# A change to a kernel

A Trainium2 kernel in raw Bass. Each change is traced through the code before it is run; then its result is given, and at the end why.

## The inputs

From the reference program:

~~~python
kernel_name = 'mk_decoder_postln_d1_seqx_r8_ef5c97'
~~~

The reference program's inputs, by name, type and shape:

~~~text
x: float32 [32, 128, 128]
ctx_1024: float32 [32, 77, 128]
L0_attn_in_proj_w: float32 [772, 128]
L0_attn_conv_w: float32 [512, 1, 4]
L0_attn_conv_b: float32 [512]
L0_attn_norm_w: float32 [256]
L0_attn_out_proj_w: float32 [128, 256]
L0_attn_dt_bias: float32 [4]
L0_attn_A_log: float32 [4]
L0_attn_D_param: float32 [4]
L0_xattn_Wq: float32 [128, 128]
L0_xattn_bq: float32 [128]
L0_xattn_Wk: float32 [128, 128]
L0_xattn_bk: float32 [128]
L0_xattn_Wv: float32 [128, 128]
L0_xattn_bv: float32 [128]
L0_ffn_keys: float32 [16, 128]
L0_ffn_w1: float32 [16, 512, 128]
L0_ffn_b1: float32 [16, 512]
L0_ffn_w2: float32 [16, 128, 512]
L0_ffn_b2: float32 [16, 128]
L0_ffn_rw: float32 [16, 128]
L0_ffn_rb: float32 [16]
~~~

## The kernel

This version passes the check below. Parts that the changes do not touch are left out, as marked.

~~~python
from contextlib import ExitStack
import numpy as np
import concourse.bass as bass
from concourse import mybir
F32 = mybir.dt.float32
F32R = mybir.dt.float32r
F16 = mybir.dt.float16
BF16 = mybir.dt.bfloat16
I32 = mybir.dt.int32
U32 = mybir.dt.uint32
ALU = mybir.AluOpType
ACT = mybir.ActivationFunctionType
AX_X = mybir.AxisListType.X
P = 128
SEQS, L, D = 32, 128, 128
TOKENS = SEQS * L
LC = 77
HEADS, HD = 4, 64
INNER = HEADS * HD
CONV = INNER + 2 * P
TAPS = 4
E, TOPK, FF = 16, 4, 512
NF = FF // P
EPS = 1e-5
GT = 4
GROUPS = SEQS // GT
# ... lines 27 to 38 stand in the diff
SKIP_DST = 1 << 20
NORM_FACT = float(1.0 / np.sqrt(np.float32(D)))
N_CONST = 21
N_WEIGHTS = 21
N_SCALED = 9
N_PLAN = 16
def decoder_layer(nc, x, xT, ctxT, in_wT, conv_w, conv_b, norm_w, out_wT, dt_bias, a_log, d_param,
                  wq, bq, wk, bk, wv, bv, keysT, w1T, b1T, w2T, b2, rwT, rb, out):
    with ExitStack() as ctx:
        def sb(name, shape, dt=F32):
            return ctx.enter_context(nc.sbuf_tensor(name, shape, dt))
        def bank(name):
            return ctx.enter_context(nc.psum_tensor(name, [P, 512], F32))
        sems = {}
        def sem(name):
            if name not in sems:
                sems[name] = ctx.enter_context(nc.semaphore(name))
            return sems[name]
        def wait(eng, name, count):
            if not (isinstance(count, int) and count <= 0):
                eng.wait_ge(sem(name), count)
        def wait_load(eng, name, g, p):
            if p is None:
                wait(eng, name, 16 * g + 16)
            else:
                wait(eng, name, 8 * (g - p) + 16)
        rows_dram = nc.dram_tensor("rows_dram", [E * REGION + STEP, ROW_W], F32).ap()
        parts_dram = nc.dram_tensor("parts_dram", [TOPK * TOKENS, D], F32).ap()
        x2_dram = nc.dram_tensor("x2_dram", [SEQS, L, D], F32).ap()
        ident = sb("ident", [P, P])
        ident16 = sb("ident16", [P, P], F16)
        causal = sb("causal", [P, P])
        after = sb("after", [P, P], F32R)
        before16 = sb("before16", [P, P], BF16)
        ones16 = sb("ones16", [P, P], BF16)
        ones = sb("ones", [P, P])
        unscale16 = sb("unscale16", [2, P], F16)
# ... lines 76 to 82 stand in the diff
        eps4 = sb("eps4", [P, GT])
        pad_rows = sb("pad_rows", [P, HALVES, ROW_W])
        conv_hi = sb("conv_hi", [P, TAPS, CONV], F32R)
        conv_lo = sb("conv_lo", [P, TAPS, CONV], F32R)
        z_hi = sb("z_hi", [P, INNER], F32R)
        z_lo = sb("z_lo", [P, INNER], F32R)
        convb = sb("convb", [P, 4])
        convb_half = sb("convb_half", [P, 4])
        out_wn = sb("out_wn", [P, 2, D])
        normw = sb("normw", [P, 2])
        dcol = sb("dcol", [P, 2])
        d_diag = sb("d_diag", [P, 2, P])
        dtb = sb("dtb", [P, HEADS])
        alog = sb("alog", [P, HEADS])
        a_exp = sb("a_exp", [P, HEADS])
        wq_s = sb("wq_s", [P, D])
        wk_s = sb("wk_s", [P, D])
        wv_n = sb("wv_n", [P, D])
        bq_s = sb("bq_s", [P, 1])
        bk_s = sb("bk_s", [P, 1])
        bv_n = sb("bv_n", [P, D])
# ... lines 104 to 116 left out
        used = {"at": 0}
        def take(*shape):
            n = int(np.prod(shape))
            v = arena[:, used["at"]:used["at"] + n]
            used["at"] += n
            assert used["at"] <= ARENA, used["at"]
            if len(shape) == 2:
                v = v.rearrange("p (a b) -> p a b", b=shape[1])
            if len(shape) == 3:
                v = v.rearrange("p (a b c) -> p a b c", b=shape[1], c=shape[2])
            return v
        in_w = take(CONV + INNER + HEADS)
        conv_wb = take(TAPS, CONV)
        conv_f = take(TAPS, CONV)
        z_half = take(INNER)
        xT_all = take(SEQS, L)
        dtw = take(8, SEQS * HEADS)
        after_f = take(P)
        before_f = take(P)
        out_w = take(2, D)
        wv_s = take(D)
        bv_s = take(D)
        b2_lo = xT_all[0:1, E:E + E // 2, :].rearrange("p e d -> p (e d)").bitcast(F16)
        b2_stage = xT_all[0:1, 0:E, :].rearrange("p e d -> p (e d)")
        used["at"] = 0
        x_tok = [take(GT, D) for _ in range(2)]
        ctx_s = [take(GT, LC + 1) for _ in range(2)]
        th = [take(GTOK) for _ in range(2)]
        xbc = take(4, GTOK)
        z_gate = take(GT, INNER)
        xdt = take(GT, INNER)
        cb_masked = take(GT, L)
        decay = [take(HEADS, L) for _ in range(2)]
        gatedT = take(GT, 2, P)
        res1 = take(GT, D)
        x1 = [take(GT, D) for _ in range(2)]
        junk = take(INNER)
        kT_s = take(GT, LC)
        used["at"] = 0
        xg = [take(HALVES, ROW_W) for _ in range(ROWS_RING)]
# ... lines 157 to 163 stand in the diff
        parts = [take(TOPK, GT * D) for _ in range(2)]
        total = [take(GT, D) for _ in range(2)]
        y_out = [take(GT, D) for _ in range(2)]
        dta = sb("dta", [P, 3, SEQS * HEADS])
        dta_g = [sb(f"dta_g{p}", [P, 3, GT * HEADS]) for p in range(2)]
        xT_g = [sb(f"xT_g{p}", [P, GT, L]) for p in range(2)]
        x_hi = [sb(f"x_hi{p}", [P, GT, PADT], F32R) for p in range(2)]
        x_lo = [sb(f"x_lo{p}", [P, GT, PADT], F32R) for p in range(2)]
        adt_hi = sb("adt_hi", [P, 2 * HEADS, L], F32R)
        adt_lo = sb("adt_lo", [P, 2 * HEADS, L], F32R)
        x1T_s = sb("x1T_s", [P, GTOK])
        qT_s = sb("qT_s", [P, GTOK])
        v_s = sb("v_s", [P, GT, D])
        prob = sb("prob", [P, GT, LC])
        probT = sb("probT", [P, GT, L])
        res2 = sb("res2", [P, GT, D])
        x2 = [sb(f"x2_{p}", [P, GT, D]) for p in range(2)]
        x2T_s = sb("x2T_s", [P, GTOK])
        rows = [sb(f"rows{p}", [P, GT, TOPK, ROW_W]) for p in range(2)]
        w1_stage = [sb(f"w1_stage{p}", [P, FF]) for p in range(2)]
        ss = sb("ss", [P, GT])
# ... lines 185 to 206 left out
        cnt = sb("cnt", [1, E])
        n_steps = sb("n_steps", [1, E])
        last_step = sb("last_step", [1, E])
        step_ef = sb("step_ef", [1, STEPS])
        steps_before = sb("steps_before", [1, STEPS])
        row_f = sb("row_f", [1, STEPS])
        step_row = sb("step_row", [1, STEPS], I32)
        step_e = sb("step_e", [1, STEPS], I32)
# ... lines 215 to 217 left out
        turn_ps = [banks[p][:, 0:STEP].bitcast(F16).rearrange("p (a b) -> p a b", a=2) for p in range(2)]
# ... lines 219 to 239 left out
        def group_loop(eng, parts_of, schedule=SCHEDULE):
            def iteration(g, p):
                for part, lag in schedule:
                    if part not in parts_of or isinstance(g, int) and not 0 <= g - lag < GROUPS:
# ... lines 244 to 253 left out
        def _(sp):
            for q in range(4):
                n = SEQS // 4
                sp.dma_start(xT_all[:, n * q:n * q + n, :],
                             xT[:, n * L * q:n * L * (q + 1)].rearrange("d (s l) -> d s l", l=L)
                             ).then_inc(sem("xT_loaded"), 16)
            def load_x(g, p):
                wait(sp, "x_lo", g - 1)
                sp.dma_start(xT_g[p][:, :, :], xT3[:, bass.ds(GT * g, GT), :]).then_inc(sem(f"xT_loaded{p}"), 16)
                wait(sp, "res1", GT * (g - 1))
                sp.dma_start(x_tok[p], x[bass.ds(GT * g, GT), :, :].rearrange("s l d -> l s d")
                             ).then_inc(sem(f"x_loaded{p}"), 16)
            def load_ctx(g, p):
                wait(sp, "v_proj", g - 1)
                wait(sp, "k_proj", g - 1)
                sp.dma_start(ctx_s[p][:, :, 0:LC],
                             ctxT[:, bass.ds(GT * g, GT), :]).then_inc(sem(f"ctx_loaded{p}"), 16)
            def load_w1(c, p):
                for n in range(2):
                    wait(sp, "w1_low", 2 * c + n - 1)
                    sp.dma_start(w1_stage[n][:, :], w1T[:, bass.ds(2 * c + n, 1), :].rearrange("d e f -> d (e f)")
                                 ).then_inc(sem(f"w1_loaded{n}"), 16)
            sp.wait_ge(sem("dt_proj"), 1)
            sp.dma_start(b2_stage, b2).then_inc(sem("b2_loaded"), 16)
            xT3 = xT.rearrange("d (s l) -> d s l", l=L)
            sp.wait_ge(sem("conv_low"), 1)
            sp.wait_ge(sem("z_low"), 1)
            sp.wait_ge(sem("dt_split"), 3)
            sp.wait_ge(sem("b2_low"), 1)
            sp.dma_start(b2_16[1:2, :, :].rearrange("p e d -> p (e d)"), b2_lo).then_inc(sem("b2_split"), 16)
            sp.wait_ge(sem("b2_split"), 16)
            sp.wait_ge(sem("masks"), 2)
            sp.wait_ge(sem("scaled"), N_SCALED)
            group_loop(sp, {"load_x": load_x, "load_w1": load_w1, "load_ctx": load_ctx})
            sp.wait_ge(sem("plan"), N_PLAN)
            for p in range(2):
                sp.wait_ge(sem(f"rows_sent{p}"), 16 * GT * TOPK * GROUPS // 2 + 16)
            with sp.Fori(0, E) as e:
                at = sp.value_load(pad_at[0:1, bass.ds(e, 1)], min_val=0, max_val=E * REGION - STEP)
                sp.dma_start(rows_dram[bass.ds(at, STEP), :].rearrange("(i p) w -> p i w", p=P),
                             pad_rows[:, :, :]).then_inc(sem("padded"), 16)
            sp.wait_ge(sem("padded"), 16 * E)
            def load_rows(j, b):
                at = sp.value_load(step_row[0:1, bass.ds(j, 1)], min_val=0, max_val=E * REGION)
                sp.dma_start(xg[b], rows_dram[bass.ds(at, STEP), :].rearrange("(i p) w -> p i w", p=P)
                             ).then_inc(sem(f"xg_loaded{b}"), 16)
            for b in range(ROWS_RING):
                load_rows(b, b)
            with sp.Fori(1, STEPS // ROWS_RING) as i:
                for b in range(ROWS_RING):
                    sp.wait_ge(sem(f"parts_sent{b % Y_RING}"), 32 * (ROWS_RING // Y_RING * (i - 1) + b // Y_RING + 1))
                    load_rows(ROWS_RING * i + b, b)
            for q in range(Y_RING):
                sp.wait_ge(sem(f"parts_sent{q}"), 32 * (STEPS // Y_RING))
            for p in range(2):
                sp.wait_ge(sem(f"x2_stored{p}"), 16 * (GROUPS // 2))
            parts_v = parts_dram.rearrange("(k n p) d -> p k n d", k=TOPK, p=P)
            def load_parts(i):
                for p in range(2):
                    wait(sp, f"normed{p}", i)
                    sp.dma_start(x2_back[p], x2_dram[bass.ds(GT * (2 * i + p), GT), :, :].rearrange("s l d -> l s d")
                                 ).then_inc(sem(f"parts_loaded{p}"), 16)
                    for k in range(TOPK):
                        sp.dma_start(parts[p][:, k, :].rearrange("p (t d) -> p t d", d=D),
                                     parts_v[:, k, bass.ds(GT * (2 * i + p), GT), :]
                                     ).then_inc(sem(f"parts_loaded{p}"), 16)
            load_parts(0)
            with sp.Fori(1, GROUPS // 2) as i:
                load_parts(i)
            for p in range(2):
                sp.wait_ge(sem(f"stored{p}"), 16 * (GROUPS // 2))
        @block.gpsimd
        def _(pool):
            pool.memset(ident[:, :], 0.0).then_inc(sem("const0"), 1)
            pool.memset(ident16[:, :], 0.0).then_inc(sem("const0"), 1)
            pool.memset(ones[:, :], 1.0).then_inc(sem("const0"), 1)
            pool.memset(pad_rows[:, :, :], 0.0).then_inc(sem("const0"), 1)
            pool.memset(upto[:, :, :], 1.0).then_inc(sem("const0"), 1)
            c = sem("constants")
            pool.memset(ones16[:, :], 1.0).then_inc(c, 1)
            pool.memset(unscale16[:, :], 1.0 / W_SCALE).then_inc(c, 1)
            pool.memset(minus_half[:, :], -0.5).then_inc(c, 1)
            pool.memset(eps4[:, :], EPS).then_inc(c, 1)
            pool.memset(carry16[1][:, :], 0.0).then_inc(c, 1)
            for p in range(2):
                pool.memset(x_hi[p][:, :, :].bitcast(F32), 0.0).then_inc(c, 1)
                pool.memset(x_lo[p][:, :, :].bitcast(F32), 0.0).then_inc(c, 1)
            pool.iota(iota_e[:, :], [[1, E]], base=0, channel_multiplier=0,
                      allow_small_or_imprecise_dtypes=True).then_inc(c, 1)
            pool.iota(region_of[:, :], [[REGION, E]], base=0, channel_multiplier=0,
# ... lines 344 to 350 stand in the diff
            pool.wait_ge(sem("const0"), 5)
            for m in (ident, ident16):
                pool.affine_select(out=m[:, :], in_=m[:, :], compare_op=ALU.not_equal, fill=1.0, base=0,
                                   pattern=[[-1, P]], channel_multiplier=1).then_inc(c, 1)
            pool.affine_select(out=causal[:, :], in_=ones[:, :], compare_op=ALU.is_ge, fill=0.0, base=0,
                               pattern=[[1, P]], channel_multiplier=-1).then_inc(c, 1)
            pool.affine_select(out=after_f, in_=ones[:, :], compare_op=ALU.is_gt, fill=0.0, base=0,
                               pattern=[[-1, P]], channel_multiplier=1).then_inc(c, 1)
            pool.affine_select(out=before_f, in_=ones[:, :], compare_op=ALU.is_gt, fill=0.0, base=0,
                               pattern=[[1, P]], channel_multiplier=-1).then_inc(c, 1)
            pool.affine_select(out=upto[:, :, :], in_=upto[:, :, :], compare_op=ALU.is_ge, fill=0.0, base=0,
                               pattern=[[1, E], [-1, E]], channel_multiplier=0).then_inc(c, 1)
            pool.iota(pad_rows[:, :, DST_COL:DST_COL + 1].bitcast(I32), [[0, HALVES]], base=SKIP_DST,
                      channel_multiplier=0).then_inc(c, 1)
            def gate():
                pool.sem_inc(sem("pool_gate"), 1)
            def split_x(g, p):
                wait(pool, "x_hi", g + 1)
                wait(pool, "z_proj", 2 * (g - 1))
                pool.tensor_tensor(x_lo[p][:, :, OFF:OFF + L], xT_g[p][:, :, :],
                                   x_hi[p][:, :, OFF:OFF + L].bitcast(F32), ALU.subtract
                                   ).then_inc(sem("x_lo"), 1)
            def spread_adt(g, p, h):
                wait(pool, "dta_g", g + 1)
                wait(pool, "seg", GT * g + 2 * h)
                gate()
                for n, dst in ((1, adt_hi), (2, adt_lo)):
                    col = dta_g[p][:, n, 2 * HEADS * h:2 * HEADS * (h + 1)]
                    pool.affine_select(out=dst[:, :, :], in_=col.unsqueeze(2).to_broadcast([P, 2 * HEADS, L]),
                                       compare_op=ALU.is_ge, fill=0.0, base=0,
                                       pattern=[[0, 2 * HEADS], [1, L]], channel_multiplier=-1
                                       ).then_inc(sem("adt"), 1)
            def inv_sqrt(n, src, name_in, count, name_out, done_count):
                wait(pool, name_in, count)
                pool.tensor_tensor(var_e[n][:, :], src, eps4[:, :], ALU.add).then_inc(sem(name_out + "_e"), 1)
# ... lines 386 to 393 stand in the diff
            def norm_a(g, p):
                inv_sqrt(0, mv[0][:, :, 1], "mv0", g + 1, "rstd0", g + 1)
            def norm_b(b, p):
                inv_sqrt(1, mv[1][:, :, 1], "mv1", b + 1, "rstd1", b + 1)
            def send_rows(c_, p, t):
                wait(pool, "pos", c_ + 1)
                wait(pool, "row_copies", c_ + 1)
                wait(pool, "row_w", c_ + 1)
                wait(pool, "row_dst", c_ + 1)
                gate()
                for k in range(TOPK):
                    n = TOPK * t + k
                    pool.indirect_dma_start(rows_dram, bass.IndirectOffsetOnAxis(ap=pos[p][:, n:n + 1], axis=0),
                                            rows[p][:, t, k, :], None).then_inc(sem(f"rows_sent{p}"), 16)
            def rows_of(t):
                return lambda c_, p: send_rows(c_, p, t)
            group_loop(pool, {"split_x": split_x, "adt0": lambda g, p: spread_adt(g, p, 0),
                              "adt1": lambda g, p: spread_adt(g, p, 1), "norm_y": norm_y, "norm_a": norm_a,
                              "norm_b": norm_b} | {f"send{t}": rows_of(t) for t in range(GT)}, POOL_SCHEDULE)
            limit = pool.to_reg(TOPK * TOKENS - 1)
            def send_parts(j, b):
                pool.wait_ge(sem("y_scaled"), HALVES * (j + 1))
                gate()
                for i in range(HALVES):
                    dst = xg[b][:, i, DST_COL:DST_COL + 1].bitcast(U32)
                    pool.indirect_dma_start(parts_dram, bass.IndirectOffsetOnAxis(ap=dst, axis=0),
                                            y_s[b % Y_RING][:, i, :], None, bounds_check=limit, oob_is_err=False
                                            ).then_inc(sem(f"parts_sent{b % Y_RING}"), 16)
            with pool.Fori(0, STEPS // ROWS_RING) as i:
                for b in range(ROWS_RING):
                    send_parts(ROWS_RING * i + b, b)
# ... lines 425 to 429 left out
        def _(act):
# ... lines 431 to 540 left out
            def row_high(c, p):
# ... lines 542 to 545 left out
                act.dma_start(x2_dram[bass.ds(GT * c, GT), :, :].rearrange("s l d -> l s d"), x2[p][:, :, :]
                              ).then_inc(sem(f"x2_stored{p}"), 16)
            def w1_high(c, p):
                for n in range(2):
                    wait_load(act, f"w1_loaded{n}", c, None)
                    act.activation(w1_hi[:, bass.ds(2 * c + n, 1), :, :].rearrange("p e f m -> p (e f m)"),
                                   w1_stage[n][:, :], ACT.Copy, scale=W_SCALE).then_inc(sem("w1_high"), 1)
            def top_exp(c, p):
# ... lines 554 to 557 left out
                act.activation(rows[p][:, :, 1:TOPK, 0:D],
                               rows[p][:, :, 0:1, 0:D].to_broadcast([P, GT, TOPK - 1, D]), ACT.Copy
# ... lines 560 to 565 left out
            def gelus(j, p, b):
                ex = act.value_load(step_e[0:1, bass.ds(j, 1)], min_val=0, max_val=E - 1)
                wait(act, "down", j - 1)
                for f in range(NF):
                    act.wait_ge(sem("up"), 2 * j + f // 2 + 1)
                    hb = banks[2 + 2 * p + f // 2]
                    act.activation(hid[p][:, f, :], hb[:, (f % 2) * STEP:(f % 2 + 1) * STEP], ACT.Gelu,
                                   bias=b1_s[:, bass.ds(ex, 1), f:f + 1].rearrange("p e f -> p (e f)"),
# ... lines 574 to 577 left out
            with act.Fori(1, STEPS // 2) as i:
                for p in range(2):
                    gelus(2 * i + p, p, 0)
            with act.Fori(0, GROUPS // 2) as i:
                for p in range(2):
                    act.wait_ge(sem(f"normed{p}"), i + 1)
                    act.dma_start(out[bass.ds(GT * (2 * i + p), GT), :, :].rearrange("s l d -> l s d"), y_out[p]
                                  ).then_inc(sem(f"stored{p}"), 16)
        @block.vector
        def _(dve):
# ... lines 588 to 593 left out
            v.tensor_tensor(dt3[:, 0, :, :], dtv, dtb[:, :].unsqueeze(1).to_broadcast([P, SEQS, HEADS]), ALU.add
# ... lines 595 to 600 left out
            v.scalar_tensor_tensor(conv_f, conv_wb, 0.5, in_w[:, INNER:INNER + CONV].unsqueeze(1).to_broadcast(
                [P, TAPS, CONV]), ALU.mult, ALU.mult).then_inc(sem("conv_full"), 1)
            dve.wait_ge(sem("dt_exp"), 1)
            v.tensor_scalar(dtw[:, 3, :], dtw[:, 2, :], 1.0, None, ALU.add).then_inc(sem("dt_onep"), 1)
            v.tensor_scalar(z_half, in_w[:, 0:INNER], 0.5, None, ALU.mult).then_inc(sem("z_full"), 1)
            dve.wait_ge(sem("dt_onep"), 1)
            v.tensor_scalar(dtw[:, 5, :], dtw[:, 3, :], -1.0, None, ALU.add).then_inc(sem("dt_log"), 1)
# ... lines 608 to 619 left out
            v.tensor_tensor(dtw[:, 7, :], dtw[:, 5, :], dtw[:, 6, :], ALU.add).then_inc(sem("dt_log"), 1)
            dve.wait_ge(sem("dt_log"), 7)
            v.scalar_tensor_tensor(dta[:, 0, :], dtw[:, 0, :], 0.0, dtw[:, 7, :], ALU.max, ALU.add
# ... lines 623 to 625 left out
            v.scalar_tensor_tensor(dt3[:, 1, :, :], dta[:, 0, :].rearrange("p (s h) -> p s h", h=HEADS), -1.0,
                                   a_exp[:, :].unsqueeze(1).to_broadcast([P, SEQS, HEADS]), ALU.mult, ALU.mult
# ... lines 628 to 645 left out
            v.scalar_tensor_tensor(route_w[:, :], keys_s[:, :], 2.0, rw_s[:, :], ALU.mult, ALU.add).then_inc(s, 1)
# ... lines 647 to 655 left out
            def group_dt(g, p):
                wait(dve, "adt", 4 * (g - 1))
                v.tensor_copy(dta_g[p][:, :, :], dta[:, :, bass.ds(GT * HEADS * g, GT * HEADS)]
                              ).then_inc(sem("dta_g"), 1)
            def silu(c):
                def run(g, p):
                    wait(dve, "conv_tanh", 4 * g + c + 1)
                    v.scalar_tensor_tensor(xbc[:, c, :], th[c % 2], 1.0, xbc[:, c, :], ALU.add, ALU.mult
                                           ).then_inc(sem("xbc"), 1)
                return run
            def z_gates(h):
                def run(g, p):
                    wait(dve, "z_tanh", 2 * g + h + 1)
                    zz = z_gate[:, 2 * h:2 * h + 2, :].rearrange("p t n -> p (t n)")
                    v.scalar_tensor_tensor(zz, zz, 1.0, front[h][:, :], ALU.add, ALU.mult
                                           ).then_inc(sem("z_gate"), 1)
                return run
            def times_dt(g, p):
                wait(dve, "dta_g", g + 1)
                wait(dve, "y", GT * g)
                for h in range(2):
                    wait(dve, "x_turned", 2 * g + h + 1)
                    dtc = dta_g[p][:, 0, 2 * HEADS * h:2 * HEADS * (h + 1)]
                    v.tensor_tensor(xdt[:, 2 * h:2 * h + 2, :].rearrange("p t (h n) -> p (t h) n", n=HD),
                                    front[h][:, :].rearrange("p (a n) -> p a n", n=HD),
                                    dtc.unsqueeze(2).to_broadcast([P, 2 * HEADS, HD]), ALU.mult
                                    ).then_inc(sem("xdt"), 1)
            def mask_cb(g, p):
                wait(dve, "cb", g + 1)
                v.tensor_tensor(cb_masked, mids[0][:, :].rearrange("p (t l) -> p t l", t=GT),
                                causal[:, :].unsqueeze(1).to_broadcast([P, GT, L]), ALU.mult
                                ).then_inc(sem("cb_masked"), 1)
            def mix(t):
                def run(g, p):
                    wait(dve, "cb_masked", g + 1)
                    wait(dve, "decay", GT * g + t + 1)
                    v.tensor_tensor(decay[t % 2], decay[t % 2],
                                    cb_masked[:, t:t + 1, :].to_broadcast([P, HEADS, L]), ALU.mult
# ... lines 694 to 719 left out
            def residual1(g, p):
# ... lines 721 to 723 left out
                for t in range(GT):
                    v.scalar_tensor_tensor(res1[:, t, :], mids[1][:, t * D:(t + 1) * D], rstd[2][:, t:t + 1],
                                           x_tok[p][:, t, :], ALU.mult, ALU.add).then_inc(sem("res1"), 1)
# ... lines 727 to 731 left out
            def v_out(b, p):
                wait(dve, "v_proj", b + 1)
                wait(dve, "attended", b)
                v.tensor_tensor(v_s[0:LC, :, :], late[0][0:LC, :].rearrange("p (t d) -> p t d", t=GT),
                                bv_n[0:LC, :].unsqueeze(1).to_broadcast([LC, GT, D]), ALU.add
                                ).then_inc(sem("v"), 1)
            def row_max(b, p):
                wait(dve, "scores", b + 1)
                wait(dve, "prob", GT * b)
                v.tensor_reduce(neg_max[:, :], late[0][:, 0:GT * LC].rearrange("p (t l) -> p t l", t=GT),
                                AX_X, ALU.max, negate=True).then_inc(sem("neg_max"), 1)
            def residual2(b, p):
# ... lines 744 to 749 left out
                for t in range(GT):
                    v.scalar_tensor_tensor(res2[:, t, :], late[0][:, t * D:(t + 1) * D], prob_rsum[:, t:t + 1],
                                           x1[p][:, t, :], ALU.mult, ALU.add).then_inc(sem("res2"), 1)
                moments(1, b, res2, "res2")
            def norm1(b, p):
                if not isinstance(b, int) or b >= 2:
# ... lines 756 to 760 left out
            def w1_low(c, p):
                for n in range(2):
                    wait(dve, "w1_high", 2 * c + n + 1)
                    hi = w1_hi[:, bass.ds(2 * c + n, 1), :, :].rearrange("p e f m -> p (e f m)")
                    lo = w1_lo[:, bass.ds(2 * c + n, 1), :, :].rearrange("p e f m -> p (e f m)")
                    v.scalar_tensor_tensor(lo, w1_stage[n][:, :], W_SCALE, hi, ALU.mult, ALU.subtract
                                           ).then_inc(sem("w1_low"), 1)
            def top_experts(c, p):
                wait(dve, "logits", c + 1)
                v.tensor_tensor(logit[:, :, :], late[1][:, 0:GT * E].rearrange("p (t e) -> p t e", t=GT),
                                route_b[:, :].unsqueeze(1).to_broadcast([P, GT, E]), ALU.add
# ... lines 772 to 786 left out
                v.tensor_tensor(d4[:, :, :], top8[:, :, 0:TOPK], top8[:, :, 0:1].to_broadcast([P, GT, TOPK]),
                                ALU.subtract).then_inc(sem("top_diff"), 1)
            def chosen(c, p):
# ... lines 790 to 792 left out
                v.tensor_scalar(rows[p][:, :, :, DST_COL].bitcast(U32),
                                dst_of[p][:, :].rearrange("p (t k) -> p t k", k=TOPK), 0.0, None, ALU.add
                                ).then_inc(sem("row_dst"), 1)
                v.tensor_scalar(dst_of[1 - p][:, :], dst_of[p][:, :], float(GTOK), None, ALU.add
                                ).then_inc(sem("dst_next"), 1)
                wait(dve, "idx_f", c + 1)
                v.tensor_tensor(onehot[:, :, :],
                                idx_f[:, :, :].rearrange("p t k -> p (t k)").unsqueeze(2).to_broadcast(
                                    [P, GT * TOPK, E]),
                                iota_e[:, :].unsqueeze(1).to_broadcast([P, GT * TOPK, E]), ALU.is_equal
# ... lines 803 to 805 left out
                with nc.allow_low_precision(reason="zeros and ones"):
                    v.tensor_reduce(picked[:, :, :], onehot[:, :, :].rearrange("p (t k) e -> p t e k", t=GT),
                                    AX_X, ALU.add).then_inc(sem("picked"), 1)
            def weights(c, p):
                wait(dve, "top_exp", c + 1)
                v.tensor_reduce(s4[:, :], e4[:, :, :], AX_X, ALU.add).then_inc(sem("top_sum"), 1)
                wait(dve, "picked", c + 1)
                v.tensor_reduce(group_n[:, :], picked[:, :, :].rearrange("p t e -> p e t"), AX_X, ALU.add
# ... lines 814 to 817 left out
                v.tensor_tensor(carry16[p][:, :], carry16[1 - p][:, :], group_n[:, :], ALU.add
                                ).then_inc(sem("carry"), 1)
                wait(dve, "top_recip", c + 1)
                v.tensor_tensor(rows[p][:, :, :, W_COL], e4[:, :, :],
                                r4[:, :].unsqueeze(2).to_broadcast([P, GT, TOPK]), ALU.mult
                                ).then_inc(sem("row_w"), 1)
            def slots(c, p):
                wait(dve, "ranks", c + 1)
                v.tensor_tensor(slot[:, :, :], late[1][:, 0:GT * E].rearrange("p (t e) -> p t e", t=GT),
                                region_of[:, :].unsqueeze(1).to_broadcast([P, GT, E]), ALU.add
                                ).then_inc(sem("slot"), 1)
                wait(dve, "slot", c + 1)
                v.tensor_tensor(onehot[:, :, :].rearrange("p (t k) e -> p t k e", t=GT),
                                onehot[:, :, :].rearrange("p (t k) e -> p t k e", t=GT),
                                slot[:, :, :].unsqueeze(2).to_broadcast([P, GT, TOPK, E]), ALU.mult
                                ).then_inc(sem("chosen"), 1)
                wait(dve, "chosen", c + 1)
                v.tensor_reduce(pos_f[:, :], onehot[:, :, :], AX_X, ALU.add).then_inc(sem("pos_f"), 1)
                wait(dve, "pos_f", c + 1)
                v.tensor_copy(pos[p][:, :], pos_f[:, :]).then_inc(sem("pos"), 1)
            group_loop(dve, {"dt": group_dt, "xdt": times_dt, "cb_masked": mask_cb, "res1": residual1,
                             "norm0": norm0, "v_out": v_out, "neg_max": row_max, "res2": residual2,
                             "norm1": norm1, "w1_low": w1_low, "top": top_experts, "chosen": chosen,
                             "weight": weights, "slots": slots}
                       | {f"xbc{c}": silu(c) for c in range(4)} | {f"z_gate{h}": z_gates(h) for h in range(2)}
                       | {f"mix{t}": mix(t) for t in range(GT)} | {f"gate{h}": gates(h) for h in range(2)})
            plan, n_plan = sem("plan"), [0]
            def planned(ins):
                ins.then_inc(plan, 1)
                n_plan[0] += 1
                dve.wait_ge(plan, n_plan[0])
            dve.wait_ge(sem("counts"), 1)
# ... lines 850 to 861 stand in the diff
            planned(v.tensor_tensor(done[:, :, :], done[:, :, :],
                                    n_steps[:, :].unsqueeze(1).to_broadcast([1, STEPS, E]), ALU.mult))
            planned(v.tensor_reduce(steps_before[:, :], done[:, :, :], AX_X, ALU.add))
            planned(v.tensor_tensor(row_f[:, :], step_no[:, :], steps_before[:, :], ALU.subtract))
            planned(v.tensor_scalar(row_f[:, :], row_f[:, :], float(STEP), None, ALU.mult))
            planned(v.scalar_tensor_tensor(row_f[:, :], step_ef[:, :], float(REGION), row_f[:, :],
                                           ALU.mult, ALU.add))
            planned(v.tensor_scalar(step_row[:, :], row_f[:, :], float(E * REGION), None, ALU.min))
            planned(v.tensor_scalar(step_e[:, :], step_ef[:, :], float(E - 1), None, ALU.min))
            assert n_plan[0] == N_PLAN
            def turned(j, p):
                dve.wait_ge(sem("rows_turned"), j + 1)
                wait(dve, "up", 2 * (j - 1))
                v.tensor_copy(xgT[p], turn_ps[p]).then_inc(sem("xgT"), 1)
            def scaled(j, p, b):
                if not isinstance(j, int) or j >= Y_RING:
                    q = b % Y_RING
                    dve.wait_ge(sem(f"parts_sent{q}"), 32 // Y_RING * (j - q))
                for i in range(HALVES):
                    dve.wait_ge(sem("down"), j + 1)
                    v.tensor_scalar(y_s[b % Y_RING][:, i, :], banks[6 + p][:, i * D:(i + 1) * D],
                                    xg[b][:, i, W_COL:W_COL + 1], None, ALU.mult).then_inc(sem("y_scaled"), 1)
            def step(j, b):
                turned(j, b % 2)
                if not isinstance(j, int) or j >= 2:
                    scaled(j - 2, b % 2, (b - 2) % ROWS_RING)
            for j in range(ROWS_RING):
                step(j, j)
            with dve.Fori(1, STEPS // ROWS_RING) as i:
                for b in range(ROWS_RING):
                    step(ROWS_RING * i + b, b)
            for j in (STEPS - 2, STEPS - 1):
                scaled(j, j % 2, j % ROWS_RING)
            def last(i):
                for p in range(2):
                    f = 2 * i + p
                    dve.wait_ge(sem(f"parts_loaded{p}"), 16 * (TOPK + 1) * (i + 1))
                    tot = total[p].rearrange("p t d -> p (t d)")
                    v.tensor_tensor(tot, x2_back[p].rearrange("p t d -> p (t d)"), parts[p][:, 0, :], ALU.add
                                    ).then_inc(sem("sum"), 1)
                    for k in range(1, TOPK):
                        dve.wait_ge(sem("sum"), TOPK * f + k)
                        v.tensor_tensor(tot, tot, parts[p][:, k, :], ALU.add).then_inc(sem("sum"), 1)
# ... lines 905 to 924 left out
        def _(pe):
# ... lines 926 to 943 left out
            def conv(c):
                def run(g, p):
# ... lines 946 to 953 left out
                    w = slice(c * P, (c + 1) * P)
# ... lines 955 to 968 left out
            def turn_x(g, p):
                wait(pe, "xbc", 4 * g + 2)
                for h in range(2):
                    wait(pe, "z_gate", 2 * g + h + 1)
                    for t in (2 * h, 2 * h + 1):
                        for c in range(2):
                            at = (t % 2) * INNER + c * P
                            ins = nc.tensor.transpose(front[h][:, at:at + P], xbc[:, c, t * L:(t + 1) * L],
                                                      ident[:, :])
                    ins.then_inc(sem("x_turned"), 1)
            def segments(t):
                def run(g, p):
                    wait(pe, "adt", 4 * g + 2 * (t // 2) + 2)
                    wait(pe, "decay", GT * g + t - 1)
                    hs = slice(HEADS * (t % 2), HEADS * (t % 2 + 1))
# ... lines 984 to 987 left out
            def pair_products(g, p):
                wait(pe, "xbc", 4 * g + 4)
                wait(pe, "gatedT", 2 * g)
                for t in range(GT):
                    ts = slice(t * L, (t + 1) * L)
                    ins = mm(mids[0][:, ts], xbc[:, 2, ts], xbc[:, 3, ts], start=True, stop=True)
                ins.then_inc(sem("cb"), 1)
            def outputs(t):
                def run(g, p):
# ... lines 997 to 1003 left out
                    for c in range(2):
                        at = (t % 2) * INNER + c * P
                        mm(ps[:, at:at + P], xbc[:, c, t * L:(t + 1) * L], d_diag[:, c, :], start=True, stop=False)
                        for h in (2 * c, 2 * c + 1):
                            at = (t % 2) * INNER + h * HD
                            ins = mm(ps[:, at:at + HD], decay[t % 2][:, h, :], xdt[:, t, h * HD:(h + 1) * HD],
# ... lines 1010 to 1012 left out
            def gate_T(g, p):
                for h in range(2):
                    wait(pe, "gated", 2 * g + h + 1)
                    for t in (2 * h, 2 * h + 1):
                        for c in range(2):
                            at = (t % 2) * INNER + c * P
                            ins = nc.tensor.transpose(mids[1 - h][:, at:at + P], z_gate[:, t, c * P:(c + 1) * P],
# ... lines 1020 to 1078 left out
            def ranks(c, p):
                wait(pe, "picked", c + 1)
                wait(pe, "carry", c)
                if not isinstance(c, int) or c + 1 < GROUPS:
# ... lines 1083 to 1086 left out
                for t in range(GT - 1):
                    n = GT - 1 - t
                    mm(ps[:, (t + 1) * E:GT * E].rearrange("p (t e) -> p t e", e=E), ones16[:, :],
                       picked[:, t:t + 1, :].to_broadcast([P, n, E]), start=False, stop=False)
                mm(ps[:, 0:GT * E].rearrange("p (t e) -> p t e", e=E), ones16[:, :],
                   carry16[1 - p][:, :].unsqueeze(1).to_broadcast([P, GT, E]), start=False, stop=True
                   ).then_inc(sem("ranks"), 1)
            group_loop(pe, {"turn_x": turn_x, "cb": pair_products, "gate_T": gate_T, "mixed": mixed,
                            "k": k_proj, "v": v_proj, "x1_T": x1_T, "q": q_proj, "scores": scores,
                            "prob_T": prob_T, "attended": attended, "x2_T": x2_T, "logits": logits,
                            "ranks": ranks}
                       | {f"conv{c}": conv(c) for c in range(4)} | {f"z{h}": z_proj(h) for h in range(2)}
                       | {f"seg{t}": segments(t) for t in range(GT)} | {f"y{t}": outputs(t) for t in range(GT)})
            pe.wait_ge(sem("carry"), GROUPS)
            pe.wait_ge(sem("xdt"), 2 * GROUPS)
            mm(banks[0][:, 0:E], ones16[:, :], carry16[(GROUPS - 1) % 2][:, :], start=True, stop=True
               ).then_inc(sem("counts"), 1)
            pe.wait_ge(sem("plan"), N_PLAN)
            pe.wait_ge(sem("w1_low"), E)
            pe.wait_ge(sem("w2_loaded"), 64)
            pe.wait_ge(sem("b2_split"), 16)
            pe.wait_ge(sem("x2"), GROUPS)
            def turn(j, p, b):
                pe.wait_ge(sem(f"xg_loaded{b}"), 16 // ROWS_RING * (j - b) + 16)
                wait(pe, "xgT", j - 1)
                for hl in range(2):
                    for i in range(HALVES):
                        ins = nc.tensor.transpose(turn_ps[p][:, hl, i * P:(i + 1) * P],
# ... lines 1115 to 1122 stand in the diff
                    ps = banks[2 + 2 * p + f // 2][:, (f % 2) * STEP:(f % 2 + 1) * STEP]
                    wh = w1_hi[:, bass.ds(ex, 1), f, :].rearrange("p e m -> p (e m)")
                    wl = w1_lo[:, bass.ds(ex, 1), f, :].rearrange("p e m -> p (e m)")
# ... lines 1126 to 1133 stand in the diff
                    for f in range(NF):
                        if i == 0:
                            pe.wait_ge(sem("hidden"), NF * j + f + 1)
                        ins = mm(ps, hid[p][:, f, i * P:(i + 1) * P],
                                 w2_s[:, bass.ds(ex, 1), f, :].rearrange("p e m -> p (e m)"),
                                 start=(f == 0), stop=False)
                    ins = mm(ps, unscale16[:, :], b2_16[:, bass.ds(ex, 1), :].rearrange("p e m -> p (e m)"),
# ... lines 1141 to 1159 stand in the diff
           L0_attn_dt_bias, L0_attn_A_log, L0_attn_D_param, L0_xattn_Wq, L0_xattn_bq, L0_xattn_Wk, L0_xattn_bk,
           L0_xattn_Wv, L0_xattn_bv, L0_ffn_keys, L0_ffn_w1, L0_ffn_b1, L0_ffn_w2, L0_ffn_b2, L0_ffn_rw,
           L0_ffn_rb):
    import concourse.bacc as _bacc
    from concourse.bass_utils import run_bass_kernel_spmd as _run
    a = [np.asarray(v) for v in (
        x, ctx_1024, L0_attn_in_proj_w, L0_attn_conv_w, L0_attn_conv_b, L0_attn_norm_w, L0_attn_out_proj_w,
        L0_attn_dt_bias, L0_attn_A_log, L0_attn_D_param, L0_xattn_Wq, L0_xattn_bq, L0_xattn_Wk, L0_xattn_bk,
        L0_xattn_Wv, L0_xattn_bv, L0_ffn_keys, L0_ffn_w1, L0_ffn_b1, L0_ffn_w2, L0_ffn_b2, L0_ffn_rw, L0_ffn_rb)]
    (xx, cc, inw, cw, cb, nw, ow, dtb, al, dp, wq, bq, wk, bk, wv, bv, keys, w1, b1, w2, b2, rw, rb) = a
    laid = dict(
        x=xx, xT=xx.reshape(TOKENS, D).T, ctxT=cc.transpose(2, 0, 1), in_wT=inw.T,
        conv_w=cw.reshape(CONV, TAPS).T.reshape(-1), conv_b=cb.reshape(4, P).T, norm_w=nw.reshape(2, P).T,
        out_wT=ow.T.reshape(2, P, D).transpose(1, 0, 2), dt_bias=dtb, a_log=al, d_param=dp,
        wq=wq, bq=bq.reshape(P, 1), wk=wk, bk=bk.reshape(P, 1), wv=wv, bv=bv, keysT=keys.T,
        w1T=w1.transpose(2, 0, 1), b1T=b1.reshape(E, NF, P).transpose(2, 0, 1),
        w2T=w2.reshape(E, D, NF, P).transpose(3, 0, 2, 1), b2=b2.reshape(1, E * D), rwT=rw.T, rb=rb)
    nc = _bacc.Bacc("TRN2", target_bir_lowering=False, num_devices=1)
    arrays, args = {}, []
    for name in _INS:
        v = np.ascontiguousarray(laid[name])
# ... lines 1181 to 1186 left out
~~~

## The check

Each version is built for the chip and then run in the instruction-level simulator with its race detector on. The run must end, and the outputs must be finite and agree with the reference within bounds. A version can fail by a data race, a semaphore race, a deadlock, NaN or inf, wrong values, a read of memory that it has not written, or a refusal by the build. The simulator fills memory that was never written with NaN and refuses most reads of bytes that still belong to an earlier tile. The race detector takes semaphore waits and drains, with what follows from them, as order. Queue order serves between TensorE's matmuls and transposes, except in the row-tile case below; on another engine it does not order a compute instruction's write after an earlier compute instruction's read, whatever the distance. It also counts as data races, when nothing orders them, two engines on one PSUM bank and 32-partition quadrant, reads included; two matmuls from different row tiles of one tiling mode into one bank and quadrant; and two Pool instructions in which different Q7 cores both read or both write the same 16 partitions, the cores being counted from each operand's start partition. A wait on an engine's compute instruction covers its earlier compute instructions. Most reads of SBUF or PSUM bytes last written under another tensor's name are refused, padding included.

## Change 1, to the kernel above

~~~diff
--- before.py
+++ after.py
@@ -27,12 +27,13 @@
 GTOK = GT * L
 PADT = 132
 OFF = TAPS - 1
-STEP = 256
+STEP = 128
 HALVES = STEP // P
 STEPS = -(-(TOPK * TOKENS + E * (STEP - 1)) // STEP)
 ROWS_RING, Y_RING = 8, 4
 STEPS += -STEPS % ROWS_RING
 REGION = TOKENS + STEP
+MULTIPLES = TOKENS // STEP
 ROW_W = 130
 W_COL, DST_COL = 128, 129
 W_SCALE = 64.0
@@ -76,7 +77,7 @@
         iota_e = sb("iota_e", [P, E])
         region_of = sb("region_of", [P, E])
         dst_of = [sb(f"dst_of{n}", [P, GT * TOPK]) for n in range(2)]
-        multiples = sb("multiples", [1, E])
+        multiples = sb("multiples", [1, MULTIPLES])
         step_no = sb("step_no", [1, STEPS])
         upto = sb("upto", [1, E, E])
         minus_half = sb("minus_half", [P, GT])
@@ -157,7 +158,8 @@
         xgT = [take(STEP).bitcast(F16).rearrange("p (a b) -> p a b", a=2) for _ in range(2)]
         hid = [take(NF, STEP) for _ in range(2)]
         y_s = [take(HALVES, D) for _ in range(Y_RING)]
-        over = take(E, E)[0:1, :, :]
+        over = take(E, MULTIPLES)[0:1, :, :]
+        before_e = take(E, E)[0:1, :, :]
         done = take(STEPS, E)[0:1, :, :]
         used["at"] = 0
         x2_back = [take(GT, D) for _ in range(2)]
@@ -344,7 +346,7 @@
                       allow_small_or_imprecise_dtypes=True).then_inc(c, 1)
             pool.iota(dst_of[0][:, :], [[L, GT], [TOKENS, TOPK]], base=0, channel_multiplier=1,
                       allow_small_or_imprecise_dtypes=True).then_inc(c, 1)
-            pool.iota(multiples[:, :], [[STEP, E]], base=0, channel_multiplier=0,
+            pool.iota(multiples[:, :], [[STEP, MULTIPLES]], base=0, channel_multiplier=0,
                       allow_small_or_imprecise_dtypes=True).then_inc(c, 1)
             pool.iota(step_no[:, :], [[1, STEPS]], base=0, channel_multiplier=0,
                       allow_small_or_imprecise_dtypes=True).then_inc(c, 1)
@@ -386,8 +388,9 @@
                 wait(pool, name_out + "_e", done_count)
                 pool.tensor_tensor(rstd[n][:, :], var_e[n][:, :], minus_half[:, :], ALU.pow).then_inc(sem(name_out), 1)
             pool.wait_ge(c, N_CONST)
-            for p in range(HALVES):
-                pool.dma_start(rows_dram[E * REGION + p * P:E * REGION + (p + 1) * P, :], pad_rows[:, p, :]
+            for p in range(2):
+                at = slice(p * STEP // 2, (p + 1) * STEP // 2)
+                pool.dma_start(rows_dram[E * REGION + at.start:E * REGION + at.stop, :], pad_rows[at, 0, :]
                                ).then_inc(sem(f"rows_sent{p}"), 16)
             def norm_y(g, p):
                 inv_sqrt(2, ss[:, :], "sumsq", GT * (g + 1), "rms", g + 1)
@@ -850,12 +853,12 @@
             planned(v.tensor_copy(cnt[:, :], banks[0][0:1, 0:E]))
             planned(v.tensor_tensor(pad_f[:, :], cnt[:, :], region_of[0:1, :], ALU.add))
             planned(v.tensor_copy(pad_at[:, :], pad_f[:, :]))
-            planned(v.tensor_tensor(over[:, :, :], cnt[:, :].unsqueeze(2).to_broadcast([1, E, E]),
-                                    multiples[:, :].unsqueeze(1).to_broadcast([1, E, E]), ALU.is_gt))
+            planned(v.tensor_tensor(over[:, :, :], cnt[:, :].unsqueeze(2).to_broadcast([1, E, MULTIPLES]),
+                                    multiples[:, :].unsqueeze(1).to_broadcast([1, E, MULTIPLES]), ALU.is_gt))
             planned(v.tensor_reduce(n_steps[:, :], over[:, :, :], AX_X, ALU.add))
-            planned(v.tensor_tensor(over[:, :, :], n_steps[:, :].unsqueeze(1).to_broadcast([1, E, E]),
+            planned(v.tensor_tensor(before_e[:, :, :], n_steps[:, :].unsqueeze(1).to_broadcast([1, E, E]),
                                     upto[:, :, :], ALU.mult))
-            planned(v.tensor_reduce(last_step[:, :], over[:, :, :], AX_X, ALU.add))
+            planned(v.tensor_reduce(last_step[:, :], before_e[:, :, :], AX_X, ALU.add))
             planned(v.tensor_tensor(done[:, :, :], last_step[:, :].unsqueeze(1).to_broadcast([1, STEPS, E]),
                                     step_no[:, :].unsqueeze(2).to_broadcast([1, STEPS, E]), ALU.is_le))
             planned(v.tensor_reduce(step_ef[:, :], done[:, :, :], AX_X, ALU.add))
@@ -1115,8 +1118,9 @@
                                                   xg[b][:, i, hl * D // 2:(hl + 1) * D // 2].bitcast(F16),
                                                   ident16[:, :])
                 ins.then_inc(sem("rows_turned"), 1)
-            def up(j, p):
-                ex = pe.value_load(step_e[0:1, bass.ds(j, 1)], min_val=0, max_val=E - 1)
+            def expert_of(j):
+                return pe.value_load(step_e[0:1, bass.ds(j, 1)], min_val=0, max_val=E - 1)
+            def up(j, p, ex):
                 wait(pe, "xgT", j + 1)
                 for f in range(NF):
                     wait(pe, "hidden", NF * (j - 2) + 2 * (f // 2) + 2)
@@ -1126,8 +1130,7 @@
                     ins = three(ps, wh, wl, xgT[p][:, 0, :], xgT[p][:, 1, :])
                     if f % 2:
                         ins.then_inc(sem("up"), 1)
-            def down(j, p):
-                ex = pe.value_load(step_e[0:1, bass.ds(j, 1)], min_val=0, max_val=E - 1)
+            def down(j, p, ex):
                 wait(pe, "y_scaled", HALVES * (j - 1))
                 for i in range(HALVES):
                     ps = banks[6 + p][:, i * D:(i + 1) * D]
@@ -1141,19 +1144,24 @@
                              start=False, stop=True)
                 ins.then_inc(sem("down"), 1)
             def step(j, b):
+                looped = not isinstance(j, int)
+                if looped or j >= 1:
+                    up_e = expert_of(j - 1)
+                if looped or j >= 2:
+                    down_e = expert_of(j - 2)
                 turn(j, b % 2, b)
-                if not isinstance(j, int) or j >= 1:
-                    up(j - 1, (b - 1) % 2)
-                if not isinstance(j, int) or j >= 2:
-                    down(j - 2, b % 2)
+                if looped or j >= 1:
+                    up(j - 1, (b - 1) % 2, up_e)
+                if looped or j >= 2:
+                    down(j - 2, b % 2, down_e)
             for j in range(ROWS_RING):
                 step(j, j)
             with pe.Fori(1, STEPS // ROWS_RING) as i:
                 for b in range(ROWS_RING):
                     step(ROWS_RING * i + b, b)
-            up(STEPS - 1, (STEPS - 1) % 2)
-            down(STEPS - 2, (STEPS - 2) % 2)
-            down(STEPS - 1, (STEPS - 1) % 2)
+            up(STEPS - 1, (STEPS - 1) % 2, expert_of(STEPS - 1))
+            for j in (STEPS - 2, STEPS - 1):
+                down(j, j % 2, expert_of(j))
 _INS = ["x", "xT", "ctxT", "in_wT", "conv_w", "conv_b", "norm_w", "out_wT", "dt_bias", "a_log", "d_param",
         "wq", "bq", "wk", "bk", "wv", "bv", "keysT", "w1T", "b1T", "w2T", "b2", "rwT", "rb"]
 def kernel(x, ctx_1024, L0_attn_in_proj_w, L0_attn_conv_w, L0_attn_conv_b, L0_attn_norm_w, L0_attn_out_proj_w,
~~~

### Trace

1. The hunks, in order.
   - Constants: `STEP` goes from 256 to 128, so `HALVES` goes from 2 to 1. `STEPS` was ceil(20464/256) = 80. It becomes ceil((16384 + 16·127)/128) = ceil(143.875) = 144, already a multiple of 8. `REGION` becomes 4224, and a new `MULTIPLES` is 4096/128 = 32.
   - `multiples`: from [1, 16] to [1, 32].
   - Arena: `over` becomes 16×32, a new `before_e` is 16×16, and `done` grows to 144×16.
   - Pool iota: writes 32 multiples.
   - Pool tail-pad DMAs: each of two now moves 64 partitions of `pad_rows[at, 0, :]`, on `rows_sent0` and `rows_sent1`.
   - Planning on Vector: `over` uses the new width, and the prefix product goes to `before_e`.
   - PE: `expert_of` loads the expert registers, and `up` and `down` take them as arguments.
   - PE `step` and tail: the loads come before `turn`, and the tail uses `expert_of`.

2. Planning values. A count is at most 4096 per expert, since an expert is picked at most once per token. `multiples` holds 0, 128, ..., 3968, and the `is_gt` sum gives ceil(cnt/128), with 32 at 4096. With only 16 entries this would saturate at 16, so the widening is needed. Both operands broadcast to [1, 16, 32], matching `over`. The reduction over X gives [1, 16], matching `n_steps`. The number of `planned` calls is unchanged, so `N_PLAN` = 16 still agrees.

3. Is `before_e` read before it is written? `planned(v.tensor_tensor(before_e[:, :, :], ...` writes all 256 elements. `planned` then waits on `plan` before the reduction into `last_step` reads them. That closes the question.

4. Arena sizes and placement, in fp32 elements.
   - Old FFN set: 2080 + 512 + 2048 + 1024 + 256 + 1280 = 7200.
   - New set: 1040 (xg) + 256 (xgT) + 1024 (hid) + 512 (y_s) + 512 (over) + 256 (before_e) + 2304 (done) = 5904.
   - The set shrinks, so the assert in `take` holds for it.
   - `over` now starts at 2832, inside the old `xbc` (2672 to 4720), and `done` covers 3600 to 5904, over parts of `xbc`, `z_gate` and `xdt`.
   - Does an earlier PE read collide? Vector waits on `counts`, incremented by a PE matmul issued after the whole PE group loop, and a wait on an engine's compute instruction covers its earlier compute instructions. That orders the PE reads. Some ScalarE lines touching these buffers are left out.
   - Outside the arena, the six [1, STEPS] tensors grow by 256 bytes each and `multiples` by 64, while `pad_rows` shrinks by 520. The net is 1080 bytes per partition. The total cannot be formed from the printed lines.

5. Tail padding. `at` is 0:64 and then 64:128. The destination rows are E·REGION + 0 to 127, exactly the STEP extra rows of `rows_dram`. The source is `pad_rows[at, 0, :]`, which exists with HALVES = 1. Each `rows_sent{p}` still gets one extra 16, so SP's `16 * GT * TOPK * GROUPS // 2 + 16` (1024 + 16) still matches. This closes.

6. Views on PE. `turn_ps` takes 128 fp32 columns, or 256 fp16, split as 2×128. The transpose with i = 0 fills 128 columns per half. `up` writes [P, 128] at (f % 2)·128 in its bank, within 512. Both are in bounds.

7. The expert registers. `expert_of(j - 1)` and `expert_of(j - 2)` run after `pe.wait_ge(sem("plan"), N_PLAN)`, so `step_e` is written. Its indices run from 0 to 143, within STEPS. Trip j = 8 loads 7 and 6, which match `up(7)` and `down(6)`. The tail does `up(143)`, `down(142)` and `down(143)`. This closes.

8. Which counts depend on HALVES? PE's `wait(pe, "y_scaled", HALVES * (j - 1))`, Pool's `HALVES * (j + 1)` and Vector's single increment per step all scale together. `xg_loaded{b}` gets 16 per load, and PE waits `16 // ROWS_RING * (j - b) + 16`. At j = 8, b = 0 that is 32, which is two loads. This is right.

9. `parts_sent{q}` remains. The producer is `for i in range(HALVES):` with one `indirect_dma_start(...).then_inc(sem(f"parts_sent{b % Y_RING}"), 16)`. It used to add 32 per step and now adds 16. Three consumers keep a literal 32:
   - Vector: `dve.wait_ge(sem(f"parts_sent{q}"), 32 // Y_RING * (j - q))`
   - SP: `32 * (ROWS_RING // Y_RING * (i - 1) + b // Y_RING + 1)`
   - SP end: `32 * (STEPS // Y_RING)`

   No hunk alters any of them.

10. Vector's first trips by hand.
    - `step(2)` to `step(5)` call `scaled(0)` to `scaled(3)`; j < 4, so there is no `parts_sent` wait. Pool sends steps 0 to 3, and each of `parts_sent0..3` reaches 16.
    - `step(6, 6)` calls `scaled(4, 0, 4)`: q = 0, and the wait is 8·(4 − 0) = 32.
    - `parts_sent0` stands at 16. Its next increment is Pool's `send_parts` for step 4, which begins with `pool.wait_ge(sem("y_scaled"), HALVES * (j + 1))` = 5.
    - `y_scaled` is 4, and the fifth increment comes from the `tensor_scalar` behind Vector's own wait in `scaled(4)`.

    Vector waits for Pool's step 4, and Pool waits for Vector's step 4. The cycle has no exit.

11. Does another increment of `parts_sent0` rescue it? The only printed one is in `send_parts`. DMA completion adds the 16 named, since the Trainium skill counts a landed DMA by its full increment of 16. Lines 425–429 after Pool's loop are left out, but Pool is blocked inside that loop at b = 4 of its first trip and cannot reach anything behind it.

12. SP in the same state. The eight initial loads finish. At i = 1, b = 0 it waits `parts_sent0` ≥ 32, which needs step 4 as well, so SP stops too. Even without Vector's wait, i = 1, b = 4 would ask for 64, meaning sends of steps 0, 4, 8 and 12, while step 12 is what that wait is holding back. The final wait would ask 32·36 = 1152 of a total of 576. PE then runs out of `xgT` and `y_scaled` progress, and ScalarE runs out of `up`.

13. Weighing. The arithmetic of the plan, the padding, the views and the register loads close on the printed lines. The stale 32 per step on `parts_sent` fails on every schedule, at the fifth expert step, before any output is stored. A race from the shifted arena layout is only a possibility through unseen ScalarE lines. The forecast is a hang, with Vector in `scaled(4)` and Pool in `send_parts(4)` waiting on each other.

Verdict before the run: it deadlocks (chance of passing: 2 in 100).

### Result

The version deadlocked.

~~~text
DeadlockException: Deadlock detected!
simulate(): machine quiescent with 5 timeline(s) still parked — deadlock:
  Core 0: DVE waits for PL, PL waits for DVE.
  The program has branches, so an instruction said to be still to come may never run.
  Core 0: DVE is stuck at I-3404 (EventSemaphore, just before kernel.py:885): parts_sent0 (Sem135) is 16 and must be >= 32. PL I-1235 (DMACopy, kernel.py:422) adds 16 on each pass of its loop, and PL is stuck in that loop at I-1254; 1 more instruction would add to it.
  Core 0: PL is stuck at I-1254 (EventSemaphore, just before kernel.py:422): y_scaled (Sem168) is 4 and must be >= 5. DVE I-3405 (TensorScalarPtr, kernel.py:885) would add 1, but comes 1 instruction after I-3404, where DVE is stuck; 11 more instructions would add to it.
  Core 0: ACT is stuck at I-7017 (FusedRegOps, just before kernel.py:575): up (Sem215) is 14 and must be >= 15. PE I-5791 (Matmult, kernel.py:933) would add 1, but comes 13 instructions after I-5758, where PE is stuck; 17 more instructions would add to it.
  Core 0: PE is stuck at I-5758 (EventSemaphore, just before kernel.py:1117): xg_loaded0 (Sem127) is 16 and must be >= 32. SP I-369 (DMACopy, kernel.py:300) would add 16, but comes 5 instructions after I-6948, where SP is stuck.
  Core 0: SP is stuck at I-6948 (FusedRegOps, just before kernel.py:299): parts_sent0 (Sem135) is 16 and must be >= 32. PL I-1235 (DMACopy, kernel.py:422) adds 16 on each pass of its loop, and PL is stuck in that loop at I-1254; 1 more instruction would add to it.
~~~

## Trying a fix

Steps 9 and 10 found it: `parts_sent0` at 16 against Vector's and SP's 32, `y_scaled` at 4 against Pool's 5. One send per step adds 16 × `HALVES` = 16. All three consumers, SP's final 1152 included, must count that; the producer is already right.

~~~diff
--- before.py
+++ after.py
@@ -304,8 +304,9 @@
             with sp.Fori(1, STEPS // ROWS_RING) as i:
                 for b in range(ROWS_RING):
-                    sp.wait_ge(sem(f"parts_sent{b % Y_RING}"), 32 * (ROWS_RING // Y_RING * (i - 1) + b // Y_RING + 1))
+                    sp.wait_ge(sem(f"parts_sent{b % Y_RING}"),
+                               16 * HALVES * (ROWS_RING // Y_RING * (i - 1) + b // Y_RING + 1))
                     load_rows(ROWS_RING * i + b, b)
             for q in range(Y_RING):
-                sp.wait_ge(sem(f"parts_sent{q}"), 32 * (STEPS // Y_RING))
+                sp.wait_ge(sem(f"parts_sent{q}"), 16 * HALVES * (STEPS // Y_RING))
             for p in range(2):
                 sp.wait_ge(sem(f"x2_stored{p}"), 16 * (GROUPS // 2))
@@ -880,5 +881,5 @@
                 if not isinstance(j, int) or j >= Y_RING:
                     q = b % Y_RING
-                    dve.wait_ge(sem(f"parts_sent{q}"), 32 // Y_RING * (j - q))
+                    dve.wait_ge(sem(f"parts_sent{q}"), 16 * HALVES // Y_RING * (j - q))
                 for i in range(HALVES):
                     dve.wait_ge(sem("down"), j + 1)
~~~

Vector asks 4·(4 − 0) = 16 at step 4, which step 0's send supplies. SP asks 16 at i = 1, b = 0 and 32 at b = 4, so each `xg` slot is reloaded only after its own send. The final wait is 16·36 = 576, the full total. Each slot's next send follows Vector's wait, so no later increment replaces a counted one. The remaining risk is a race or wrong value behind left-out ScalarE lines after the arena shift; the printed chains make it small. Chance of passing: 90 in 100.

The patched version passed the check.

The run confirms that the three rescaled waits let every expert step finish with right values; the patched version was not run on a chip. The patch cures the fault: each wait counts exactly the sends its buffer needs, with no order beyond that and no part of the change given up. The three waits, in two hunks, were tested together, so none is proven alone. The printed lines show no further place to mend.

## Why change 1 failed

The deciding rule is arithmetic in the code: a wait passes only if increments that do not depend on it can reach its threshold, and a threshold meant to stand for a number of steps is that number times the increments per step. `HALVES` sets how many scatters `send_parts` issues, so the threshold has to carry `HALVES` too. In the passing kernel `HALVES` = 2 made 16·2 agree with the literal 32.

A chip would hang too (not run): the Trainium skill's page on debugging hangs lists unsatisfiable semaphore waits as a cause.

The trace in hindsight. The forecast was right, by the right cause. Steps 9 and 10 decided it, and both hold.

Step 12 is false in "PE then runs out of `xgT` and `y_scaled` progress". PE stopped at I-5758 on `xg_loaded0`, in `turn` for step 8. `xgT` had reached 7, and `down(5)` needed only a `y_scaled` of 4.

Step 11 rested partly on left-out lines. The message settles it: for `parts_sent0` it names I-1235 and counts one more instruction, and the printed loop has just two such sends, at b = 0 and b = 4.

Step 4 left ScalarE's accesses to the shifted arena and the total space open. The failing run stopped too early to settle the later steps, but the patched version keeps the same layout and passed.

To carry over. When a change alters a loop count that sets how many semaphore increments a step makes, find every wait on that semaphore and check whether its threshold is written from that count or as a literal fitted to the old value.
